# Transformer block with causal attention and shared plus routed expert feed-forward

A Trainium2 kernel in raw Bass, and a series of changes to it. Each change is traced through the code, then its result is given.

The kernel runs one transformer block over 8 batches of 512 tokens: modulated layer norms, rotary attention, routing, then a shared and a routed expert feed-forward. A software-pipelined batch loop does the attention of one batch, the projections of the next and the routing of the previous, with PE filling eight PSUM banks that ACT and DVE read out while Pool computes norm scales and rotary parts. Tokens are then sorted by expert, scattered by Pool into `sorted_rows`, processed in 63 blocks of 128 rows by the expert matmuls, and scattered back into `routed_rows`. The shared expert runs between these phases and adds its gated result to `x_all` through `sh_gated`. Ordering between engines is by explicit semaphores, with waits computed from batch or block numbers by the class `At`.

## The inputs

The reference program's inputs, by name, type and shape:

~~~text
L0_attn_x: float32 [8, 512, 128]
L0_attn_w_q: float32 [8, 8, 16]
L0_attn_w_k: float32 [8, 8, 16]
L0_attn_w_v: float32 [8, 8, 16]
L0_ffn_gate_w: float32 [128, 32]
L0_ffn_shared_gate_w: float32 [128, 256]
L0_ffn_shared_up_w: float32 [128, 256]
L0_ffn_shared_down_w: float32 [256, 128]
L0_ffn_routed_gate_w: float32 [32, 128, 256]
L0_ffn_routed_up_w: float32 [32, 128, 256]
L0_ffn_routed_down_w: float32 [32, 256, 128]
L0_c: float32 [8, 128]
L0_wmod: float32 [128, 768]
~~~

## The kernel

This version passes the check below. Parts that the changes do not touch are left out, as marked.

~~~python
from contextlib import ExitStack
import concourse.bass as bass
from concourse import mybir
F32 = mybir.dt.float32
BF16 = mybir.dt.bfloat16
I32 = mybir.dt.int32
ALU = mybir.AluOpType
ACT = mybir.ActivationFunctionType
AX = mybir.AxisListType
P = 128
D = 128
NB = 8
T = 512
TILES = T // P
HEADS = 16
HEAD_D = D // HEADS
E = 32
F = 256
FC = F // P
TOKENS = NB * T
BLOCKS = (TOKENS - E) // P + E
ROW = D + 1
GAMMA = float(D) ** -0.5
EPS = 1e-5
FLOOR = 0.25
C_ID, C_UP, C_MASK, C_HEAD = 0, P, 2 * P, 3 * P
C_COS = 4 * P
C_SIN = C_COS + TILES * D
C_REV = C_SIN + TILES * D // 2
C_ROW = C_REV + E
C_ALL = C_ROW + 1
class At:
    def __init__(self, k, i=None, period=2):
        self.k, self.i, self.period = k, i, period
    def __add__(self, n):
        return At(self.k + n, self.i, self.period)
    def count(self, per, extra):
        c = per * self.k + extra
        return c if self.i is None else self.i * (per * self.period) + c
    @property
    def number(self):
        return self.count(1, 0)
    def turn(self, ring, per=1, extra=0):
        c = per * (self.k // ring) + extra
        return c if self.i is None else self.i * (per * self.period // ring) + c
# ... lines 46 to 53 left out
USES = transposes_in_order()
USES_PER_BATCH = 9
USES_OF_BANK = [(len(USES) + 1) // 2, len(USES) // 2]
SORT_STEPS = 3 + (E.bit_length() - 1) + 2
def use_of(kind, b):
    n = USES[kind, b.k]
    bank, before = n % 2, n // 2
    return bank, before if b.i is None else b.i * USES_PER_BATCH + before
def block_program(nc, x, w_q, w_k, w_v, gate_w, sg_w, su_w, sd_w, rg_w, ru_w, rd_w, c, wmod, table, sel, out):
    with ExitStack() as ctx:
        def sb(name, shape, dt=F32):
            return ctx.enter_context(nc.sbuf_tensor(name, shape, dt))
        def sem(name):
            return ctx.enter_context(nc.semaphore(name))
        bank = [ctx.enter_context(nc.psum_tensor(f"bank{n}", [P, 512], F32)) for n in range(8)]
        sorted_rows = nc.dram_tensor("sorted_rows", (BLOCKS * P, ROW), F32).ap()
        routed_rows = nc.dram_tensor("routed_rows", (TOKENS, D), F32).ap()
        w_gu = sb("w_gu", [P, E, 2 * F])
        x_all = sb("x_all", [P, NB, TILES, D])
        h2t_all = sb("h2t_all", [P, NB, T])
        xs_all = sb("xs_all", [P, NB, TILES, D])
        tab = sb("tab", [P, C_ALL])
        w_v_full = sb("w_v_full", [P, D])
        w_qkv = sb("w_qkv", [P, 2, 3 * D])
        w_router = sb("w_router", [P, E])
        w_sgu = sb("w_sgu", [P, 2, F])
# ... lines 80 to 95 left out
            def carve(*shape):
                n = 1
                for size in shape:
                    n *= size
                piece = part[:, at[0]:at[0] + n]
                at[0] += n
                names = "abc"[:len(shape)]
                return piece.rearrange(f"p ({' '.join(names)}) -> p {' '.join(names)}", **dict(zip(names, shape)))
# ... lines 104 to 106 left out
        ht = carve(2, T)
        qkv = carve(2, TILES, 3 * D)
        rot = carve(TILES, 2 * D)
        qkt = carve(2, T)
        probs = carve(2, T)
        probs_t = carve(2, TILES, P)
        rope_c = carve(2, 2 * D)
        rope_s = carve(2, 2 * D)
        w_down = arena[:, 0:E * FC * D].rearrange("p (e c n) -> p e c n", e=E, c=FC)
        base_wide = arena[:, E * FC * D:E * FC * D + NB * TILES * E].rearrange("p (b j e) -> p b j e", b=NB, j=TILES)
        sh_act_t = arena[:, E * FC * D:E * FC * D + 2 * FC * T].rearrange("p (r c t) -> p r c t", r=2, c=FC)
        normed2 = sb("normed2", [P, TILES, D])
        ht2 = sb("ht2", [P, 2, T])
        stats = sb("stats", [P, 2, TILES, 6])
        mean_var = sb("mean_var", [P, 2, TILES, 2])
        var_eps = sb("var_eps", [P, 2, TILES])
        rstd = sb("rstd", [P, 2, TILES])
        neg_max = sb("neg_max", [P, TILES])
        row_sum = sb("row_sum", [P, 2, TILES])
# ... lines 126 to 144 left out
        PAD = E // 2
# ... lines 146 to 167 left out
        w_rep = carve(3, D)
        base_tiles = h2t_all
        ident = tab[:, C_ID:C_ID + P]
        cosines = tab[:, C_COS:C_SIN].rearrange("p (j d) -> p j d", j=TILES)
        sines = tab[:, C_SIN:C_REV].rearrange("p (j d) -> p j d", j=TILES)
        reversed_e = tab[:, C_REV:C_REV + E]
        row_number = tab[:, C_ROW:C_ROW + 1]
        x_tok = x.rearrange("b (j p) d -> p b j d", p=P)
        out_tok = out.rearrange("b (j p) d -> p b j d", p=P)
        routed_tok = routed_rows.rearrange("(b j p) d -> p b j d", p=P, j=TILES)
        s_table = sem("s_table")
        s_cond = sem("s_cond")
        s_weights = sem("s_weights")
        s_x = [sem("s_x_first"), sem("s_x_rest")]
        s_shared_w = sem("s_shared_w")
        s_routed_w = sem("s_routed_w")
        s_down_w = sem("s_down_w")
        blank_made = sem("blank_made")
        blank_kept = sem("blank_kept")
        ids_made = sem("ids_made")
        consts_made = sem("consts_made")
        CONSTS = 6
# ... lines 190 to 195 left out
        G_STEPS = 5
# ... lines 197 to 257 left out
        BT = bank[0:2]
        BQ = bank[2:4]
        BS = bank[4:6]
        BY = bank[6]
        BR = bank[7]
        logits = BR[:, 0:TILES * E].rearrange("p (j e) -> p j e", e=E)
        R0 = 256
        rank_ps = BR[:, R0:R0 + (TILES + 1) * E].rearrange("p (j e) -> p j e", e=E)
        def apart(eng, sem_, value):
            if not isinstance(value, int):
                value = eng.to_reg(value)
                eng.wait_ge(s_table, 16)
            eng.wait_ge(sem_, value)
        def batches(eng, step):
            step(At(-1))
            step(At(0))
            with eng.Fori(0, (NB - 2) // 2) as i:
                step(At(1, i))
                step(At(2, i))
            step(At(NB - 1))
            step(At(NB))
        def shared_batches(eng, step):
            step(At(0))
            with eng.Fori(0, (NB - 2) // 2) as i:
                step(At(1, i))
                step(At(2, i))
            step(At(NB - 1))
            step(At(NB))
        def blocks(eng, step):
            for k in range(-1, 6):
                step(At(k, None, 4))
            with eng.Fori(0, (BLOCKS - 7) // 4) as i:
                for k in range(6, 10):
                    step(At(k, i, 4))
            for k in (BLOCKS - 1, BLOCKS, BLOCKS + 1):
                step(At(k, None, 4))
        def in_range(b, n):
            return b.i is not None or 0 <= b.k < n
        def layer_norm_turn(b, n):
            if n == 0:
                return b.count(2, -1) if b.k >= 2 else b.k + 1
            return b.count(2, 4) if b.i is not None else NB + 1 + b.k
        block = ctx.enter_context(nc.Block())
        @block.sync
        def _(sp):
            sp.dma_start(tab[:, :], table).then_inc(s_table, 16)
            sp.dma_start(x_all[:, 0], x_tok[:, 0]).then_inc(s_x[0], 16)
            sp.dma_start(sel_sb[:, :, :], sel).then_inc(s_cond, 16)
            sp.dma_start(wmod_sb[:, :], wmod).then_inc(s_cond, 16)
            sp.dma_start(c_cols[:, :], c.rearrange("b d -> d b"), allow_slow_non_contiguous=True).then_inc(s_cond, 16)
            for n, w in enumerate((w_q, w_k, w_v)):
                for q in range(HEAD_D):
# ... lines 310 to 319 left out
            sp.dma_start(sorted_rows.rearrange("(b p) n -> p b n", p=P),
                         blank[:, :].unsqueeze(1).broadcast_to([P, BLOCKS, ROW])).then_inc(blank_kept, 16)
            for e in range(0, E, 8):
                sp.dma_start(w_gu[:, e:e + 8, 0:F], rg_w[e:e + 8].rearrange("e p n -> p e n")).then_inc(s_routed_w, 16)
                sp.dma_start(w_gu[:, e:e + 8, F:2 * F], ru_w[e:e + 8].rearrange("e p n -> p e n")).then_inc(s_routed_w, 16)
            def keep(b):
                bk, before = use_of("n2", b)
                sp.wait_ge(t_out[bk], before + 1)
                sp.dma_start(h2t_all[:, b.number], ht2[:, b.k % 2]).then_inc(h2t_kept[b.k % 2], 16)
            keep(At(0))
            with sp.Fori(0, (NB - 2) // 2) as i:
                keep(At(1, i))
                keep(At(2, i))
            keep(At(NB - 1))
            sp.wait_ge(rank_done, NB)
            for e in range(0, E, 8):
                sp.dma_start(w_down[:, e:e + 8], rd_w[e:e + 8].rearrange("e (c p) n -> p e c n", p=P)).then_inc(s_down_w, 16)
            def load_xs(b):
                if b.k >= 2:
                    sp.wait_ge(scattered[b.k % 2], b.turn(2, 16 * TILES, 0))
                sp.dma_start(xs_ring[:, b.k % 2, :, 0:D], xs_all[:, b.number]).then_inc(xs_in[b.k % 2], 16)
            for n in range(2):
                sp.wait_ge(t_out[n], USES_OF_BANK[n])
            load_xs(At(0))
            load_xs(At(1))
            with sp.Fori(0, (NB - 2) // 2) as i:
                load_xs(At(2, i))
                load_xs(At(3, i))
            for n in range(2):
                sp.wait_ge(scattered[n], 16 * TILES * NB // 2)
            def load_rows(b):
                if b.k >= 4:
                    sp.wait_ge(c_tfull, b.count(1, -3))
                    sp.wait_ge(ids_kept, b.count(1, -3))
                sp.dma_start(rows_in[:, b.k % 4], sorted_rows[bass.ds(b.count(P, 0), P), :]
                             ).then_inc(rows_in_s[b.k % 4], 16)
# ... lines 356 to 362 left out
            for n in range(4):
                sp.wait_ge(unsorted[n], 16 * len(range(n, BLOCKS, 4)))
            for b in range(NB):
                sp.dma_start(base_tiles[:, b].rearrange("p (j d) -> p j d", j=TILES), routed_tok[:, b]
# ... lines 367 to 372 left out
        def _(pool):
# ... lines 374 to 380 left out
            def rstd_of(b, n):
                apart(pool, aggr_done, layer_norm_turn(b, n))
                nc.gpsimd.tensor_scalar(var_eps[:, n], mean_var[:, n, :, 1], EPS, None, ALU.add).then_inc(eps_done, 1)
                pool.wait_ge(eps_done, layer_norm_turn(b, n))
                nc.gpsimd.tensor_tensor(rstd[:, n], var_eps[:, n], minus_half[:, :], ALU.pow).then_inc(rstd_done, 1)
            def value_weights(b):
# ... lines 387 to 391 left out
                nc.gpsimd.tensor_tensor(w_qkv[:, b.k % 2, 2 * D:3 * D], w_v_full[:, :],
                                        gate_rows[:, b.number, 0], ALU.mult).then_inc(wv_ready, 1)
            def rope(b, j):
                qk = qkv[:, b.k % 2, j, 0:2 * D].rearrange("p (q i two) -> p q i two", q=2, two=2)
# ... lines 396 to 400 left out
                nc.gpsimd.tensor_tensor(s[:, :, :, 0], qk[:, :, :, 1], sine, ALU.mult)
                nc.gpsimd.tensor_tensor(s[:, :, :, 1], qk[:, :, :, 0], sine, ALU.mult).then_inc(sin_done, 1)
                pool.wait_ge(sin_done, b.count(TILES, j + 1))
                pool.wait_ge(cos_done, b.count(TILES, j + 1))
# ... lines 405 to 410 left out
                nc.gpsimd.tensor_tensor(r[:, :, :, 1], c_[:, :, :, 1], s[:, :, :, 1], ALU.add).then_inc(rot_done, 1)
            def step(b):
                if in_range(b + 1, NB):
                    rstd_of(b + 1, 0)
                    value_weights(b + 1)
                if in_range(b + -1, NB):
                    rstd_of(b + -1, 1)
                if in_range(b + 1, NB):
                    for j in range(TILES):
                        rope(b + 1, j)
# ... lines 421 to 423 left out
            def scatter(b):
# ... lines 425 to 427 left out
                if b.k >= 2:
                    apart(pool, scattered[r], b.turn(2, 16 * TILES, 0))
                nc.gpsimd.tensor_copy(pos_ring[:, r], pos_all[:, b.number]).then_inc(ids_in, 1)
                nc.gpsimd.tensor_copy(xs_ring[:, r, :, D].bitcast(I32), ids_all[:, b.number]).then_inc(ids_in, 1)
                apart(pool, ids_in, b.count(2, 2))
                apart(pool, xs_in[r], b.turn(2, 16, 16))
                for j in range(TILES):
                    nc.gpsimd.indirect_dma_start(
                        out=sorted_rows, out_offset=bass.IndirectOffsetOnAxis(ap=pos_ring[:, r, j:j + 1], axis=0),
                        in_=xs_ring[:, r, j], in_offset=None).then_inc(scattered[r], 16)
            scatter(At(0))
            scatter(At(1))
# ... lines 440 to 442 left out
            def block_step(b):
                if in_range(b, BLOCKS):
                    r = b.k % 4
                    if b.k >= 4:
                        apart(pool, unsorted[r], b.turn(4, 16, 0))
                    apart(pool, rows_in_s[r], b.turn(4, 16, 16))
                    nc.gpsimd.tensor_copy(ids_out[:, r:r + 1], rows_in[:, r, D:ROW].bitcast(I32)).then_inc(ids_kept, 1)
                o = b + -2
                if in_range(o, BLOCKS):
                    r = o.k % 4
                    apart(pool, ids_kept, o.count(1, 1))
                    apart(pool, c_dout, o.count(1, 1))
                    nc.gpsimd.indirect_dma_start(
                        out=routed_rows, out_offset=bass.IndirectOffsetOnAxis(ap=ids_out[:, r:r + 1], axis=0),
                        in_=rows_out[:, r], in_offset=None, bounds_check=TOKENS - 1, oob_is_err=False).then_inc(unsorted[r], 16)
            blocks(nc.gpsimd, block_step)
        @block.tensor
        def _(pe):
            pe.wait_ge(s_cond, 48)
            pe.wait_ge(c_step, 3)
            for n, part in enumerate((0, 1, 3, 4)):
                nc.tensor.matmul(BR[:, n * NB:(n + 1) * NB], wmod_sb[:, part * D:(part + 1) * D], c_silu[:, :],
                                 start=True, stop=True)
            for n, part in enumerate((2, 5)):
                last = nc.tensor.matmul(BY[0:NB, n * D:(n + 1) * D], c_silu[:, :], wmod_sb[:, part * D:(part + 1) * D],
                                        start=True, stop=True)
            last.then_inc(mod_full, 1)
            pe.wait_ge(g_step, G_STEPS)
            for b in range(NB):
                last = nc.tensor.matmul(bank[b // 2][:, (b % 2) * 2 * D:(b % 2 + 1) * 2 * D], sel_sb[:, b], g_rows[:, :],
                                        start=True, stop=True)
                if b % 2:
                    last.then_inc(rows_full, 1)
            pe.wait_ge(rows_out_done, 4)
            pe.wait_ge(mod_out, 2)
            pe.wait_ge(consts_made, CONSTS)
            pe.wait_ge(w_made, 4)
            def bank_for(kind, b):
                bk, before = use_of(kind, b)
                if not isinstance(before, int) or before:
                    pe.wait_ge(t_out[bk], before)
                return BT[bk], t_full[bk]
            def read_out(kind, b):
                bk, before = use_of(kind, b)
                pe.wait_ge(t_out[bk], before + 1)
            def normed_t(b):
                pe.wait_ge(norm1_done, b.count(1, 1))
                to, full = bank_for("n1", b)
                for j in range(TILES):
                    last = nc.tensor.transpose(to[:, j * P:(j + 1) * P], normed[:, b.k % 2, j], ident)
                last.then_inc(full, 1)
            def project(b, j):
# ... lines 495 to 499 left out
                nc.tensor.matmul(BQ[j % 2][:, 0:3 * D], ht[:, b.k % 2, j * P:(j + 1) * P], w_qkv[:, b.k % 2],
                                 start=True, stop=True).then_inc(q_full[j % 2], 1)
            def rotated_t(b, half):
                pe.wait_ge(rot_done, b.count(TILES, 2 * half + 2))
# ... lines 504 to 507 left out
                                                   rot[:, 2 * half + j, q * D:(q + 1) * D], ident)
                last.then_inc(full, 1)
            def scores(b, j):
                if j == 0:
                    read_out("qk0", b)
                    read_out("qk1", b)
                if not (b.k == 0 and j < 2):
                    pe.wait_ge(exp_done, b.count(TILES, j - 1))
                nc.tensor.matmul(BS[j % 2][:, 0:(j + 1) * P], qkt[:, 0, j * P:(j + 1) * P], qkt[:, 1, 0:(j + 1) * P],
                                 start=True, stop=True)
                nc.tensor.matmul(BS[j % 2][:, j * P:(j + 1) * P], ident_b[:, :], mask_b[:, :],
                                 start=False, stop=True, skip_group_check=True).then_inc(s_full, 1)
            def probs_turned(b, j):
                pe.wait_ge(exp_done, b.count(TILES, j + 1))
                to, full = bank_for(f"p{j}", b)
                for k in range(j + 1):
                    last = nc.tensor.transpose(to[:, k * P:(k + 1) * P], probs[:, j % 2, k * P:(k + 1) * P], ident)
                last.then_inc(full, 1)
            def values(b, j):
                read_out(f"p{j}", b)
                if j == 0 and b.k > 0:
# ... lines 529 to 533 left out
            def second_t(b):
                pe.wait_ge(norm2_done, b.count(1, 1))
                to, full = bank_for("n2", b)
                for j in range(TILES):
                    last = nc.tensor.transpose(to[:, j * P:(j + 1) * P], normed2[:, j], ident)
                last.then_inc(full, 1)
            def route(b):
                read_out("n2", b)
                pe.wait_ge(rank_step, b.count(2, 1))
                for j in range(TILES):
                    last = nc.tensor.matmul(logits[:, j], ht2[:, b.k % 2, j * P:(j + 1) * P], w_router[:, :],
                                            start=True, stop=True)
                last.then_inc(r_full, 1)
            def rows_again(b):
                to, full = bank_for("h2", b)
                for j in range(TILES):
                    last = nc.tensor.transpose(to[:, j * P:(j + 1) * P], ht2[:, b.k % 2, j * P:(j + 1) * P], ident)
                last.then_inc(full, 1)
            def rank(b):
                pe.wait_ge(onehot_done, b.count(1, 1))
                nc.tensor.matmul(rank_ps, upper_b[:, :], onehot[:, b.number], start=True, stop=True)
                for j in range(TILES):
                    last = nc.tensor.matmul(rank_ps[:, j + 1:], ones_b[:, :],
                                            onehot[:, b.number, j:j + 1].broadcast_to([P, TILES - j, E]),
                                            start=False, stop=True, skip_group_check=True)
                last.then_inc(r_full, 1)
            def step(b):
                now, nxt, prev = in_range(b, NB), in_range(b + 1, NB), in_range(b + -1, NB)
                if now:
                    rotated_t(b, 0)
                    rotated_t(b, 1)
                    scores(b, 0)
                    scores(b, 1)
                if nxt:
                    normed_t(b + 1)
                if now:
                    probs_turned(b, 0)
                    scores(b, 2)
                    probs_turned(b, 1)
                if nxt:
                    project(b + 1, 0)
                if now:
                    values(b, 0)
                    scores(b, 3)
                if nxt:
                    project(b + 1, 1)
                if prev:
                    second_t(b + -1)
                if now:
                    values(b, 1)
                    probs_turned(b, 2)
                if nxt:
                    project(b + 1, 2)
                if prev:
                    route(b + -1)
                if now:
                    values(b, 2)
                if nxt:
                    project(b + 1, 3)
                if now:
                    probs_turned(b, 3)
                if prev:
                    rows_again(b + -1)
                if now:
                    values(b, 3)
                if prev:
                    rank(b + -1)
# ... lines 601 to 603 left out
            for n in range(2):
                pe.wait_ge(t_out[n], USES_OF_BANK[n])
            for n in range(2):
                pe.wait_ge(h2t_kept[n], 16 * NB // 2)
            def shared_up(b):
                for ch in range(FC):
                    for gu in range(2):
                        if b.k > 0:
                            pe.wait_ge(act_done if gu else silu_done, b.count(FC, ch + 1 - FC))
                        nc.tensor.matmul(bank[2 * ch + gu][:, :], w_sgu[:, gu, ch * P:(ch + 1) * P],
                                         h2t_all[:, b.number], start=True, stop=True).then_inc(gu_full, 1)
            def shared_down(b):
                pe.wait_ge(act_done, b.count(FC, FC))
                for j in range(TILES):
                    for ch in range(FC):
# ... lines 619 to 622 left out
            def shared_step(b):
                if in_range(b, NB):
                    shared_up(b)
                if b.k == NB - 1:
                    pe.wait_ge(sort_step, SORT_STEPS)
                    nc.tensor.matmul(BR[0:1, 0:P], expert_col[:, :], ident, start=True, stop=True).then_inc(expert_full, 1)
                if in_range(b + -1, NB):
                    shared_down(b + -1)
            shared_batches(nc.tensor, shared_step)
            pe.wait_ge(s_routed_w, 16 * 2 * E // 8)
            pe.wait_ge(s_down_w, 16 * E // 8)
            pe.wait_ge(expert_done, 1)
            pe.wait_ge(base_done, NB + 1)
            def rows_turned(b):
                pe.wait_ge(rows_in_s[b.k % 4], b.turn(4, 16, 16))
                if b.k >= 2:
                    pe.wait_ge(c_tout, b.count(1, -1))
                nc.tensor.transpose(bank[b.k % 2][:, 0:P], rows_in[:, b.k % 4, 0:D], ident).then_inc(c_tfull, 1)
            def expert_up(b):
                e = pe.value_load(expert_row[0:1, bass.ds(b.number, 1)], min_val=0, max_val=E - 1)
                pe.wait_ge(c_tout, b.count(1, 1))
                if b.k >= 2:
                    pe.wait_ge(c_act, b.count(1, -1))
                nc.tensor.matmul(bank[2 + b.k % 2][:, :], rows_t[:, b.k % 2], w_gu[:, bass.ds(e, 1)].rearrange(
                    "p e n -> p (e n)"), start=True, stop=True).then_inc(c_gfull, 1)
            def act_turned(b):
                pe.wait_ge(c_act, b.count(1, 1))
                if b.k >= 2:
                    pe.wait_ge(c_aout, b.count(1, -1))
                for ch in range(FC):
                    last = nc.tensor.transpose(bank[4 + b.k % 2][:, ch * P:(ch + 1) * P],
                                               r_act[:, b.k % 2, ch * P:(ch + 1) * P], ident)
                last.then_inc(c_afull, 1)
            def expert_down(b):
                e = pe.value_load(expert_row[0:1, bass.ds(b.number, 1)], min_val=0, max_val=E - 1)
                pe.wait_ge(c_aout, b.count(1, 1))
                if b.k >= 2:
                    pe.wait_ge(c_dout, b.count(1, -1))
                for ch in range(FC):
                    last = nc.tensor.matmul(bank[6 + b.k % 2][:, 0:D], r_act_t[:, b.k % 2, ch],
                                            w_down[:, bass.ds(e, 1), ch].rearrange("p e n -> p (e n)"),
                                            start=(ch == 0), stop=(ch == FC - 1))
                last.then_inc(c_dfull, 1)
            def block_step(b):
                if in_range(b + 1, BLOCKS):
                    rows_turned(b + 1)
                if in_range(b, BLOCKS):
                    expert_up(b)
                if in_range(b + -2, BLOCKS):
                    expert_down(b + -2)
                if in_range(b + -1, BLOCKS):
                    act_turned(b + -1)
            blocks(nc.tensor, block_step)
        @block.scalar
        def _(act):
            act.wait_ge(s_cond, 48)
            nc.scalar.activation(c_exp[:, :], c_cols[:, :], ACT.Exp, scale=-1.0).then_inc(c_exp_done, 1)
            for n in range(4):
                act.wait_ge(rows_full, n + 1)
                nc.scalar.copy(gate_rows[:, 2 * n:2 * n + 2].rearrange("p b g d -> p (b g d)"), bank[n][:, :]
                               ).then_inc(rows_out_done, 1)
            def full(kind, b, indexed=False):
                bk, before = use_of(kind, b)
                if indexed:
                    apart(act, t_full[bk], before + 1)
                else:
                    act.wait_ge(t_full[bk], before + 1)
                return BT[bk], t_out[bk]
            def rotated_out(b, half):
                frm, done = full(f"qk{half}", b)
                nc.scalar.copy(qkt[:, :, half * 2 * P:(half + 1) * 2 * P], frm[:, :].rearrange("p (q t) -> p q t", q=2)
                               ).then_inc(done, 1)
            def modulated_out(b, kind, dest, n):
                frm, done = full(kind, b, indexed=True)
                nc.scalar.activation(dest[:, b.k % 2], frm[:, :], ACT.Identity,
                                     bias=mod_cols[:, n, bass.ds(b.number, 1)],
                                     scale=mod_cols[:, n + 1, bass.ds(b.number, 1)]).then_inc(done, 1)
            def exponentials(b, j):
                act.wait_ge(max_done, b.count(TILES, j + 1))
# ... lines 702 to 708 left out
            def project_out(b, j):
                act.wait_ge(q_full[j % 2], b.count(2, j // 2 + 1))
                if j == 0 and b.k >= 2:
                    act.wait_ge(y_full, b.count(TILES, -TILES))
                nc.scalar.copy(qkv[:, b.k % 2, j], BQ[j % 2][:, 0:3 * D]).then_inc(q_out[j % 2], 1)
            def probs_out(b, j):
                frm, done = full(f"p{j}", b)
                act.wait_ge(y_full, b.count(TILES, j - 1))
                nc.scalar.copy(probs_t[:, j % 2, 0:j + 1], frm[:, 0:(j + 1) * P].rearrange("p (k t) -> p k t", t=P)
                               ).then_inc(done, 1)
            def second_out(b):
                modulated_out(b, "n2", ht2, 2)
            def sigmoid_exp(b):
                act.wait_ge(top_done, b.count(1, 1))
                nc.scalar.activation(top_exp[:, b.k % 2], top_logit[:, b.k % 2], ACT.Exp, scale=-1.0).then_inc(sig_exp, 1)
            def scaled_out(b):
# ... lines 725 to 730 left out
                act.wait_ge(h2t_kept[b.k % 2], b.turn(2, 16, 16))
            def step(b):
                now, nxt, prev = in_range(b, NB), in_range(b + 1, NB), in_range(b + -1, NB)
                if now:
                    rotated_out(b, 0)
                    rotated_out(b, 1)
                if now:
                    exponentials(b, 0)
                if nxt:
                    modulated_out(b + 1, "n1", ht, 0)
                if now:
                    exponentials(b, 1)
                    exponentials(b, 2)
                if nxt:
                    project_out(b + 1, 0)
                if now:
                    exponentials(b, 3)
                if nxt:
                    project_out(b + 1, 1)
                if prev:
                    second_out(b + -1)
                if now:
                    probs_out(b, 2)
                if nxt:
                    project_out(b + 1, 2)
                    project_out(b + 1, 3)
                if now:
                    probs_out(b, 3)
                if prev:
                    sigmoid_exp(b + -1)
                    scaled_out(b + -1)
            act.wait_ge(mod_out, 2)
            batches(nc.scalar, step)
            def shared_silu(b):
                for ch in range(FC):
                    act.wait_ge(gu_full, b.count(2 * FC, 2 * ch + 1))
                    if b.k > 0:
                        act.wait_ge(act_done, b.count(FC, ch + 1 - FC))
                    nc.scalar.activation(sh_silu[:, ch], bank[2 * ch][:, :], ACT.Silu).then_inc(silu_done, 1)
            shared_silu(At(0))
            with nc.scalar.Fori(0, (NB - 2) // 2) as i:
# ... lines 772 to 774 left out
            def block_step(b):
                n = b + 1
                if in_range(n, BLOCKS):
                    act.wait_ge(c_tfull, n.count(1, 1))
                    if n.k >= 2:
                        act.wait_ge(c_gfull, n.count(1, -1))
                    nc.scalar.copy(rows_t[:, n.k % 2], bank[n.k % 2][:, 0:P]).then_inc(c_tout, 1)
                if in_range(b, BLOCKS):
                    act.wait_ge(c_gfull, b.count(1, 1))
                    if b.k >= 2:
                        act.wait_ge(c_act, b.count(1, -1))
                    nc.scalar.activation(r_silu[:, b.k % 2], bank[2 + b.k % 2][:, 0:F], ACT.Silu).then_inc(c_silu_done, 1)
                o = b + -2
                if in_range(o, BLOCKS):
                    act.wait_ge(c_dfull, o.count(1, 1))
                    if o.k >= 4:
                        act.wait_ge(unsorted[o.k % 4], o.turn(4, 16, 0))
                    nc.scalar.copy(rows_out[:, o.k % 4], bank[6 + o.k % 2][:, 0:D]).then_inc(c_dout, 1)
            blocks(nc.scalar, block_step)
        @block.vector
        def _(dve):
            V = nc.vector
            dve.wait_ge(s_table, 16)
            V.tensor_copy(ident_b[:, :], ident).then_inc(consts_made, 1)
            V.tensor_copy(upper_b[:, :], tab[:, C_UP:C_UP + P]).then_inc(consts_made, 1)
            V.tensor_copy(mask_b[:, :], tab[:, C_MASK:C_MASK + P]).then_inc(consts_made, 1)
            V.memset(ones_b[:, :], 1.0).then_inc(consts_made, 1)
            V.memset(onehot[:, :, TILES], 0.0).then_inc(consts_made, 1)
            V.memset(ends[:, :, 0:PAD], 0.0).then_inc(consts_made, 1)
            V.memset(ranks[:, 1, TILES], 0.0).then_inc(rank_step, 1)
            V.memset(own_rank[:, :, :], 0.0).then_inc(rank_step, 1)
            V.memset(sh_gated[:, :, :], 0.0).then_inc(base_done, 1)
            dve.wait_ge(consts_made, CONSTS)
            dve.wait_ge(c_exp_done, 1)
            V.tensor_scalar(c_den[:, :], c_exp[:, :], 1.0, None, ALU.add).then_inc(c_step, 1)
            dve.wait_ge(c_step, 1)
            V.reciprocal(c_inv[:, :], c_den[:, :]).then_inc(c_step, 1)
            dve.wait_ge(c_step, 2)
            V.tensor_tensor(c_silu[:, :], c_cols[:, :], c_inv[:, :], ALU.mult).then_inc(c_step, 1)
            dve.wait_ge(s_weights, 16 * (3 * HEAD_D + 1))
            head = tab[:, C_HEAD:C_HEAD + D]
            V.scalar_tensor_tensor(out=w_qkv[:, 0, 0:D], in0=w_rep[:, 0], scalar=GAMMA, in1=head,
                                   op0=ALU.mult, op1=ALU.mult).then_inc(w_made, 1)
            V.tensor_tensor(w_qkv[:, 0, D:2 * D], w_rep[:, 1], head, ALU.mult).then_inc(w_made, 1)
            V.tensor_tensor(w_v_full[:, :], w_rep[:, 2], head, ALU.mult).then_inc(w_made, 1)
            dve.wait_ge(w_made, 3)
            V.tensor_copy(w_qkv[:, 1, 0:2 * D], w_qkv[:, 0, 0:2 * D]).then_inc(w_made, 1)
# ... lines 822 to 824 left out
            V.tensor_copy(kept[:, :, 0], cols[:, :, 0]).then_inc(mod_out, 1)
            V.tensor_scalar(kept[:, :, 1], cols[:, :, 1], 1.0, None, ALU.add).then_inc(mod_out, 1)
            g = BY[0:NB, 0:2 * D]
            V.tensor_scalar(g_sign[:, :], g, 0.0, 2.0, ALU.is_ge, ALU.mult).then_inc(g_step, 1)
            V.tensor_copy(g_abs[:, :], g).then_inc(g_step, 1)
            dve.wait_ge(g_step, 2)
            V.scalar_tensor_tensor(out=g_rows[:, :], in0=g_abs[:, :], scalar=-1.0, in1=g_abs[:, :],
                                   op0=ALU.mult, op1=ALU.max).then_inc(g_step, 1)
            dve.wait_ge(g_step, 3)
            V.tensor_scalar(g_abs[:, :], g_rows[:, :], FLOOR, None, ALU.max).then_inc(g_step, 1)
            dve.wait_ge(g_step, 4)
            V.scalar_tensor_tensor(out=g_rows[:, :], in0=g_sign[:, :], scalar=1.0, in1=g_abs[:, :],
                                   op0=ALU.subtract, op1=ALU.mult).then_inc(g_step, 1)
            def statistics(b, n):
                if n == 0 and b.k == 0:
# ... lines 840 to 851 left out
            def normalise(b, n):
# ... lines 853 to 856 left out
                for j in range(TILES):
                    dest = normed2[:, j] if n else normed[:, b.k % 2, j]
                    last = V.tensor_scalar(dest, x_all[:, b.number, j], mean_var[:, n, j, 0:1], rstd[:, n, j:j + 1],
                                           ALU.subtract, ALU.mult)
                last.then_inc(norm2_done if n else norm1_done, 1)
            def cosine_part(b, j):
                dve.wait_ge(q_out[j % 2], b.count(2, j // 2 + 1))
                if not (b.k == 0 and j < 2):
                    dve.wait_ge(rot_done, b.count(TILES, j - 1))
                V.tensor_tensor(rope_c[:, j % 2].rearrange("p (q d) -> p q d", q=2),
                                qkv[:, b.k % 2, j, 0:2 * D].rearrange("p (q d) -> p q d", q=2),
                                cosines[:, j].unsqueeze(1).broadcast_to([P, 2, D]), ALU.mult).then_inc(cos_done, 1)
            def row_max(b, j):
                dve.wait_ge(s_full, b.count(TILES, j + 1))
                if b.k > 0:
                    dve.wait_ge(exp_done, b.count(TILES, j + 1 - TILES))
                V.tensor_reduce(neg_max[:, j:j + 1], BS[j % 2][:, 0:(j + 1) * P], AX.X, ALU.max, negate=True
                                ).then_inc(max_done, 1)
            def probs_out(b, j):
                bk, before = use_of(f"p{j}", b)
                dve.wait_ge(t_full[bk], before + 1)
                if b.k > 0:
                    dve.wait_ge(y_full, b.count(TILES, j + 3 - TILES))
                V.tensor_copy(probs_t[:, j % 2, 0:j + 1], BT[bk][:, 0:(j + 1) * P].rearrange("p (k t) -> p k t", t=P)
                              ).then_inc(t_out[bk], 1)
# ... lines 882 to 905 left out
            def score_of(b):
                dve.wait_ge(sig_exp, b.count(1, 1))
                V.tensor_scalar(top_den[:, :], top_exp[:, b.k % 2], 1.0, None, ALU.add).then_inc(g_step, 1)
                dve.wait_ge(g_step, b.count(1, G_STEPS + 1))
                V.reciprocal(score[:, b.k % 2], top_den[:, :]).then_inc(score_done, 1)
# ... lines 911 to 920 left out
            def step(b):
                now, nxt, prev = in_range(b, NB), in_range(b + 1, NB), in_range(b + -1, NB)
                if nxt:
                    statistics(b + 1, 0)
                if prev:
                    attention_out(b + -1)
                if now:
                    row_max(b, 0)
                if nxt:
                    normalise(b + 1, 0)
                if now:
                    row_max(b, 1)
                if prev:
                    statistics(b + -1, 1)
                if now:
                    probs_out(b, 0)
                    row_max(b, 2)
                if prev:
                    normalise(b + -1, 1)
                if now:
                    probs_out(b, 1)
                if nxt:
                    cosine_part(b + 1, 0)
                if now:
                    row_max(b, 3)
                if nxt:
                    cosine_part(b + 1, 1)
                    cosine_part(b + 1, 2)
                if prev:
                    choose(b + -1)
                if nxt:
                    cosine_part(b + 1, 3)
                if prev:
                    score_of(b + -1)
                    ranks_out(b + -1)
            batches(V, step)
            steps = [0]
            def chained(ins):
                steps[0] += 1
                ins.then_inc(sort_step, 1)
                dve.wait_ge(sort_step, steps[0])
# ... lines 962 to 980 left out
                                   ).then_inc(pos_done, 1)
            def shared_act(b):
                for ch in range(FC):
                    dve.wait_ge(silu_done, b.count(FC, ch + 1))
                    dve.wait_ge(gu_full, b.count(2 * FC, 2 * ch + 2))
                    V.tensor_tensor(sh_act_t[:, b.k % 2, ch], sh_silu[:, ch], bank[2 * ch + 1][:, :], ALU.mult
                                    ).then_inc(act_done, 1)
            def shared_base(b):
                dve.wait_ge(d_full, b.count(1, 1))
                dve.wait_ge(base_done, b.count(1, 1))
                V.tensor_tensor(sh_gated[:, :, :], bank[4 + b.k % 2][:, :].rearrange("p (j d) -> p j d", j=TILES),
                                gate_rows[:, b.number, 1:2].broadcast_to([P, TILES, D]), ALU.mult).then_inc(gated, 1)
                dve.wait_ge(gated, b.count(1, 1))
                V.tensor_tensor(x_all[:, b.number], x_all[:, b.number], sh_gated[:, :, :], ALU.add).then_inc(base_done, 1)
            def shared_step(b):
                if in_range(b, NB):
                    shared_act(b)
                if b.k == NB - 1:
                    dve.wait_ge(expert_full, 1)
                    V.tensor_scalar(expert_row[:, :], BR[0:1, 0:P], float(E - 1), None, ALU.min).then_inc(expert_done, 1)
                if in_range(b + -1, NB):
                    shared_base(b + -1)
            shared_batches(V, shared_step)
            def block_step(b):
                if in_range(b, BLOCKS):
                    dve.wait_ge(c_silu_done, b.count(1, 1))
                    if b.k >= 2:
                        dve.wait_ge(c_afull, b.count(1, -1))
                    V.tensor_tensor(r_act[:, b.k % 2], r_silu[:, b.k % 2], bank[2 + b.k % 2][:, F:2 * F], ALU.mult
                                    ).then_inc(c_act, 1)
                o = b + -1
                if in_range(o, BLOCKS):
                    dve.wait_ge(c_afull, o.count(1, 1))
                    if o.k >= 2:
                        dve.wait_ge(c_dfull, o.count(1, -1))
                    V.tensor_copy(r_act_t[:, o.k % 2], bank[4 + o.k % 2][:, 0:F].rearrange("p (c t) -> p c t", c=FC)
                                  ).then_inc(c_aout, 1)
# ... lines 1018 to 1025 left out
_INS = ["L0_attn_x", "L0_attn_w_q", "L0_attn_w_k", "L0_attn_w_v", "L0_ffn_gate_w", "L0_ffn_shared_gate_w",
# ... lines 1027 to 1049 left out
def kernel(**inputs):
# ... lines 1051 to 1057 left out
    for name, a in [(n, _np.ascontiguousarray(inputs[n])) for n in _INS] + [("table", table), ("sel", sel)]:
        arrays[f"in_{name}"] = a
        args.append(nc.dram_tensor(f"in_{name}", a.shape, _mybir.dt.from_np(a.dtype), kind="ExternalInput").ap())
    args.append(nc.dram_tensor("out_0", (NB, T, D), F32, kind="ExternalOutput").ap())
# ... lines 1062 to 1065 left out
~~~

## The check

Each version is built for the chip and then run in the instruction-level simulator with its race detector on. The run must end, and the outputs must be finite and agree with the reference within bounds. A version can fail by a data race (a PSUM bank conflict among them), a semaphore race, a deadlock, NaN or inf, wrong values, a read of memory that it has not written, or a refusal by the build. The simulator fills memory that was never written with NaN and refuses most reads of bytes that still belong to an earlier tile.

## Change 1, to the kernel above

~~~diff
--- before.py
+++ after.py
@@ -555,7 +555,7 @@
                 for j in range(TILES):
                     last = nc.tensor.matmul(rank_ps[:, j + 1:], ones_b[:, :],
                                             onehot[:, b.number, j:j + 1].broadcast_to([P, TILES - j, E]),
-                                            start=False, stop=True, skip_group_check=True)
+                                            start=False, stop=(j == TILES - 1), skip_group_check=True)
                 last.then_inc(r_full, 1)
             def step(b):
                 now, nxt, prev = in_range(b, NB), in_range(b + 1, NB), in_range(b + -1, NB)
@@ -632,7 +632,7 @@
             pe.wait_ge(s_routed_w, 16 * 2 * E // 8)
             pe.wait_ge(s_down_w, 16 * E // 8)
             pe.wait_ge(expert_done, 1)
-            pe.wait_ge(base_done, NB + 1)
+            pe.wait_ge(base_done, NB)
             def rows_turned(b):
                 pe.wait_ge(rows_in_s[b.k % 4], b.turn(4, 16, 16))
                 if b.k >= 2:
~~~

The change sets `stop` only on the last of the `ones_b` matmuls in `rank`, and lowers PE's wait on `base_done` before the expert blocks from `NB + 1` to `NB`. Two things are to be checked: whether every bank that `shared_base(NB - 1)` reads is still ordered before PE's next write to it, and whether all columns of `rank_ps` are complete and readable at `r_full`.

`shared_base(NB - 1)` reads one bank: `bank[4 + b.k % 2]` with `b.k` = 7, so `bank[5]`. `base_done` rises once for the memset and once per add, so 8 covers the adds of batches 0 to 6 and leaves batch 7 open. PE's next write to `bank[5]` is `act_turned(1)`, behind `pe.wait_ge(c_act, b.count(1, 1))`, a wait for 2. Only DVE's multiply into `r_act` raises `c_act`, and that code follows `shared_batches(V, shared_step)`. By then DVE has passed `dve.wait_ge(gated, b.count(1, 1))` for 8, so the multiply that reads `bank[5]` is complete before PE writes.

`rank` opens with the `upper_b` matmul, `start=True`, over all 160 columns of `rank_ps`. Four `start=False` matmuls then add to the columns from tile j + 1 on. The Trainium skill's PSUM page measures no effect of `last_mm`, which `stop` marks; accumulation follows the written bits. `last` is the j = 3 matmul, and matmuls complete in program order, so every column is complete at `r_full`.

Verdict: it passes the check.

Result: the version passed the check.

## Change 2, to the kernel above

~~~diff
--- before.py
+++ after.py
@@ -454,7 +454,7 @@
                     apart(pool, c_dout, o.count(1, 1))
                     nc.gpsimd.indirect_dma_start(
                         out=routed_rows, out_offset=bass.IndirectOffsetOnAxis(ap=ids_out[:, r:r + 1], axis=0),
-                        in_=rows_out[:, r], in_offset=None, bounds_check=TOKENS - 1, oob_is_err=False).then_inc(unsorted[r], 16)
+                        in_=rows_out[:, r], in_offset=None).then_inc(unsorted[r], 16)
             blocks(nc.gpsimd, block_step)
         @block.tensor
         def _(pe):
@@ -467,7 +467,7 @@
                 last = nc.tensor.matmul(BY[0:NB, n * D:(n + 1) * D], c_silu[:, :], wmod_sb[:, part * D:(part + 1) * D],
                                         start=True, stop=True)
             last.then_inc(mod_full, 1)
-            pe.wait_ge(g_step, G_STEPS)
+            pe.wait_ge(g_step, 3)
             for b in range(NB):
                 last = nc.tensor.matmul(bank[b // 2][:, (b % 2) * 2 * D:(b % 2 + 1) * 2 * D], sel_sb[:, b], g_rows[:, :],
                                         start=True, stop=True)
@@ -514,7 +514,7 @@
                 if not (b.k == 0 and j < 2):
                     pe.wait_ge(exp_done, b.count(TILES, j - 1))
                 nc.tensor.matmul(BS[j % 2][:, 0:(j + 1) * P], qkt[:, 0, j * P:(j + 1) * P], qkt[:, 1, 0:(j + 1) * P],
-                                 start=True, stop=True)
+                                 start=True, stop=False)
                 nc.tensor.matmul(BS[j % 2][:, j * P:(j + 1) * P], ident_b[:, :], mask_b[:, :],
                                  start=False, stop=True, skip_group_check=True).then_inc(s_full, 1)
             def probs_turned(b, j):
~~~

The change drops the bounds check from the scatter into `routed_rows`, lowers PE's `g_step` wait to 3, and clears `stop` on the first `scores` matmul. Two things are to be checked: whether `g_rows` holds its final values when the `sel_sb` matmuls read it, and whether every index in `ids_out`, padding rows included, lies inside `routed_rows`.

`g_step` rises five times in DVE's prologue: `g_sign`, the copy to `g_abs`, `g_rows` as |g| at 3, the floored `g_abs` at 4, and `g_rows` again as sign times floored size at 5. PE passes `pe.wait_ge(g_step, 3)` with only |g| in `g_rows`, and its eight matmuls with `sel_sb[:, b]` read that. DVE's fifth operation waits for `g_step` at 4, its own count, and for nothing from PE. The final write of `g_rows` is therefore unordered with PE's reads, and the reads lack the floor and the sign.

`sorted_rows` has 63 × 128 = 8064 rows for 4096 tokens, so 3968 rows are padding. `routed_rows` has 4096 rows, each a token's. Without the bounds check a padding id falls outside the tensor or on a token's row, which is a second fault. That scatter belongs to the expert blocks, long after the prologue.

On the chip the cleared `stop` changes nothing, since `last_mm` behaves like no flag. The race on `g_rows` is met first.

Verdict: it fails with a data race.

Result: the version failed with a data race.

~~~text
RaceCondition: Single-core race (core 0)
WRITE(g_rows) without proper synchronization with prior op READ(g_rows) which is PE instruction #14, but this WRITE is only synchronized with PE instructions through #6.
Prior Instruction I-806 :  PE Matmult out=[dt.float32@bank3_set+256:[[512, 128], [1, 256]]] in=[dt.float32@g_rows_set:[[256, 8], [1, 256]], dt.float32@xs_all_set+896:[[4096, 8], [1, 128]]] start_tensor_calc=True stop_tensor_calc=True tile_size=(32, 128) tile_position=(0, 0)  update:S[rows_full]++1
[cut]
~~~

## Change 3, to the kernel above

~~~diff
--- before.py
+++ after.py
@@ -67,7 +67,7 @@
             return ctx.enter_context(nc.semaphore(name))
         bank = [ctx.enter_context(nc.psum_tensor(f"bank{n}", [P, 512], F32)) for n in range(8)]
         sorted_rows = nc.dram_tensor("sorted_rows", (BLOCKS * P, ROW), F32).ap()
-        routed_rows = nc.dram_tensor("routed_rows", (TOKENS, D), F32).ap()
+        routed_rows = nc.dram_tensor("routed_rows", (TOKENS + P, D), F32).ap()
         w_gu = sb("w_gu", [P, E, 2 * F])
         x_all = sb("x_all", [P, NB, TILES, D])
         h2t_all = sb("h2t_all", [P, NB, T])
@@ -174,7 +174,7 @@
         row_number = tab[:, C_ROW:C_ROW + 1]
         x_tok = x.rearrange("b (j p) d -> p b j d", p=P)
         out_tok = out.rearrange("b (j p) d -> p b j d", p=P)
-        routed_tok = routed_rows.rearrange("(b j p) d -> p b j d", p=P, j=TILES)
+        routed_tok = routed_rows[0:TOKENS, :].rearrange("(b j p) d -> p b j d", p=P, j=TILES)
         s_table = sem("s_table")
         s_cond = sem("s_cond")
         s_weights = sem("s_weights")
@@ -338,8 +338,6 @@
                 if b.k >= 2:
                     sp.wait_ge(scattered[b.k % 2], b.turn(2, 16 * TILES, 0))
                 sp.dma_start(xs_ring[:, b.k % 2, :, 0:D], xs_all[:, b.number]).then_inc(xs_in[b.k % 2], 16)
-            for n in range(2):
-                sp.wait_ge(t_out[n], USES_OF_BANK[n])
             load_xs(At(0))
             load_xs(At(1))
             with sp.Fori(0, (NB - 2) // 2) as i:
@@ -454,7 +452,7 @@
                     apart(pool, c_dout, o.count(1, 1))
                     nc.gpsimd.indirect_dma_start(
                         out=routed_rows, out_offset=bass.IndirectOffsetOnAxis(ap=ids_out[:, r:r + 1], axis=0),
-                        in_=rows_out[:, r], in_offset=None, bounds_check=TOKENS - 1, oob_is_err=False).then_inc(unsorted[r], 16)
+                        in_=rows_out[:, r], in_offset=None).then_inc(unsorted[r], 16)
             blocks(nc.gpsimd, block_step)
         @block.tensor
         def _(pe):
@@ -632,7 +630,7 @@
             pe.wait_ge(s_routed_w, 16 * 2 * E // 8)
             pe.wait_ge(s_down_w, 16 * E // 8)
             pe.wait_ge(expert_done, 1)
-            pe.wait_ge(base_done, NB + 1)
+            pe.wait_ge(base_done, NB)
             def rows_turned(b):
                 pe.wait_ge(rows_in_s[b.k % 4], b.turn(4, 16, 16))
                 if b.k >= 2:
@@ -803,7 +801,6 @@
             V.memset(ends[:, :, 0:PAD], 0.0).then_inc(consts_made, 1)
             V.memset(ranks[:, 1, TILES], 0.0).then_inc(rank_step, 1)
             V.memset(own_rank[:, :, :], 0.0).then_inc(rank_step, 1)
-            V.memset(sh_gated[:, :, :], 0.0).then_inc(base_done, 1)
             dve.wait_ge(consts_made, CONSTS)
             dve.wait_ge(c_exp_done, 1)
             V.tensor_scalar(c_den[:, :], c_exp[:, :], 1.0, None, ALU.add).then_inc(c_step, 1)
@@ -987,7 +984,6 @@
                                     ).then_inc(act_done, 1)
             def shared_base(b):
                 dve.wait_ge(d_full, b.count(1, 1))
-                dve.wait_ge(base_done, b.count(1, 1))
                 V.tensor_tensor(sh_gated[:, :, :], bank[4 + b.k % 2][:, :].rearrange("p (j d) -> p j d", j=TILES),
                                 gate_rows[:, b.number, 1:2].broadcast_to([P, TILES, D]), ALU.mult).then_inc(gated, 1)
                 dve.wait_ge(gated, b.count(1, 1))
~~~

The change pads `routed_rows` by `P` rows, drops its scatter's bounds check, removes SP's `t_out` waits before `load_xs`, and removes the `sh_gated` memset with its `base_done` count and wait. Two things are to be checked: whether every write of `xs_all` is ordered before the `load_xs` that reads it, and whether every `ids_out` index lies inside the padded `routed_rows`.

DVE reaches `ranks_out(7)` after `score_of(7)`, which waits for `sigmoid_exp(7)` on ACT. `scaled_out(7)`, the write of batch 7 in `xs_all`, is issued after that, so `rank_done` at 8 does not cover it. This is a fault, but batch 7's load also waits for `scattered[1]` at 192: slot 1 must first be loaded and scattered three times, each scatter waiting on its load and each later load on the scatter before. In the padded tensor `routed_tok` ends at row 4095, so ids from 4096 to 4223 lie inside and touch nothing read back; the ids of the padding rows are set in lines left out. Neither place is where the order first breaks.

That is `sh_gated`, in the first trip of the shared loop. DVE runs `shared_base(0)`, `shared_act(2)`, `shared_base(1)`. The first add reads `sh_gated` and the second multiply overwrites it. `d_full` at 2 needs `act_done` at 4, and `silu_done` and `gu_full` for batch 2 need no more. `shared_act(1)` supplies that count before the add is issued, and `gated` covers only the first multiply. With the `base_done` wait gone, the write races with the add's read.

Verdict: it fails with a data race.

Result: the version failed with a data race.

~~~text
RaceCondition: Single-core race (core 0)
WRITE(sh_gated) without proper synchronization with prior op READ(sh_gated) which is DVE instruction #434, but this WRITE is only synchronized with DVE instructions through #433.
Prior Instruction I-3218 : DVE TensorTensor out=[dt.float32@x_all_set:R[DVE_tmp_3223][[4096, 128], [1, 512]]] in=[dt.float32@x_all_set:R[DVE_tmp_3223][[4096, 128], [1, 512]], dt.float32@sh_gated_set:[[512, 128], [1, 512]]] op=AluOpType.add  update:S[base_done]++1
Current Instruction I-3242 : DVE TensorTensor out=[dt.float32@sh_gated_set:[[512, 128], [1, 512]]] in=[dt.float32@bank5_set:[[512, 128], [1, 512]], dt.float32@gate_rows_set:R[DVE_tmp_3249][[2048, 128], [0, 4], [1, 128]]] op=AluOpType.mult  update:S[gated]++1
~~~
